# Setup semaphores renamed across all five engine programs, and an unused parameter dropped from a helper

A Trainium2 kernel in raw Bass, reviewed for correctness before it was run.

## The reference

~~~python
import numpy as np
import jax
import jax.numpy as jnp
def _softmax(x, axis=-1):
    return jax.nn.softmax(x, axis=axis)
def _gelu(x):
    return jax.nn.gelu(x, approximate=True)
def _silu(x):
    return jax.nn.silu(x)
def _sigmoid(x):
    return jax.nn.sigmoid(x)
def _layernorm(x, axis=-1, eps=1e-05):
    m = jnp.mean(x, axis=axis, keepdims=True)
    v = jnp.var(x, axis=axis, keepdims=True)
    return (x - m) / jnp.sqrt(v + eps)
def _scatter_add(tgt, idx, src, axis=0):
    return tgt.at[idx].add(src)
def _segment_sum(src, seg, n):
    return jax.ops.segment_sum(src, seg, n)
kernel_name = 'mk_seq_preln_d1_jaxref_r4_77cb8c'
def setup_inputs(seed: int=0):
    np.random.seed(seed)
    _w = jnp.asarray
    def _L0_attn_setup():
        import jax, jax.numpy as jnp
        import numpy as np
        BLOCK = 64
        EPS = 1e-06
        def _silu(x):
            return x * jax.nn.sigmoid(x)
        key = jax.random.key(seed)
        k1, k2, k3, k4 = jax.random.split(key, 4)
        embed_dim, hidden_dim = (512, 512)
        b, n, h = (2, 1024, 16)
        x = jax.random.normal(k1, (b, n, embed_dim), dtype=jnp.float32)
        slope_rate = jax.random.uniform(k2, (h, 1, 1), dtype=jnp.float32, minval=0.01, maxval=1.0)
        W_qkvu = jax.random.normal(k3, (4 * hidden_dim, embed_dim), dtype=jnp.float32) / np.sqrt(embed_dim)
        W_out = jax.random.normal(k4, (embed_dim, hidden_dim), dtype=jnp.float32) / np.sqrt(hidden_dim)
        return {'x': x, 'slope_rate': slope_rate, 'W_qkvu': W_qkvu, 'W_out': W_out}
    _L0_attn_in = _L0_attn_setup()
    def _L0_ffn_setup():
        import jax, jax.numpy as jnp
        import numpy as np
        HIDDEN = 512
        INTER = 1408
        B, S = (2, 512)
        def _ternary(key, shape):
            return jax.random.randint(key, shape, -1, 2).astype(jnp.float32)
        key = jax.random.key(seed)
        ks = jax.random.split(key, 7)
        x = jax.random.normal(ks[0], (B, S, HIDDEN), dtype=jnp.float32)
        gate_w = _ternary(ks[1], (INTER, HIDDEN))
        up_w = _ternary(ks[2], (INTER, HIDDEN))
        down_w = _ternary(ks[3], (HIDDEN, INTER))
        gate_s = jax.random.uniform(ks[4], (INTER,), minval=0.01, maxval=0.1, dtype=jnp.float32)
        up_s = jax.random.uniform(ks[5], (INTER,), minval=0.01, maxval=0.1, dtype=jnp.float32)
        down_s = jax.random.uniform(ks[6], (HIDDEN,), minval=0.01, maxval=0.1, dtype=jnp.float32)
        return {'x': x, 'gate_w': gate_w, 'up_w': up_w, 'down_w': down_w, 'gate_s': gate_s, 'up_s': up_s, 'down_s': down_s}
    _L0_ffn_in = _L0_ffn_setup()
    _d = {'L0_attn_x': _L0_attn_in['x'], 'L0_attn_slope_rate': _L0_attn_in['slope_rate'], 'L0_attn_W_qkvu': _L0_attn_in['W_qkvu'], 'L0_attn_W_out': _L0_attn_in['W_out'], 'L0_ffn_gate_w': _L0_ffn_in['gate_w'], 'L0_ffn_up_w': _L0_ffn_in['up_w'], 'L0_ffn_down_w': _L0_ffn_in['down_w'], 'L0_ffn_gate_s': _L0_ffn_in['gate_s'], 'L0_ffn_up_s': _L0_ffn_in['up_s'], 'L0_ffn_down_s': _L0_ffn_in['down_s']}
    _x0 = _d['L0_attn_x']
    _d['L0_attn_x'] = jax.random.normal(jax.random.fold_in(jax.random.key(seed), 1), (4, 1024, 512), dtype=_x0.dtype)
    del _x0
    return _d
def reference(L0_attn_x, L0_attn_slope_rate, L0_attn_W_qkvu, L0_attn_W_out, L0_ffn_gate_w, L0_ffn_up_w, L0_ffn_down_w, L0_ffn_gate_s, L0_ffn_up_s, L0_ffn_down_s):
    def _L0_attn_ref(x, slope_rate, W_qkvu, W_out):
        import jax, jax.numpy as jnp
        import numpy as np
        BLOCK = 64
        EPS = 1e-06
        def _silu(x):
            return x * jax.nn.sigmoid(x)
        b, n, embed_dim = x.shape
        h = slope_rate.shape[0]
        hidden_dim = W_qkvu.shape[0] // 4
        d = hidden_dim // h
        NB = n // BLOCK
        qkvu = x @ W_qkvu.T
        q, k, v, u = jnp.split(qkvu, 4, axis=-1)
        def to_heads(t):
            return t.reshape(b, n, h, d).transpose(0, 2, 1, 3)
        q = _silu(to_heads(q))
        k = _silu(to_heads(k))
        v = to_heads(v)
        s = slope_rate
        arr = jnp.arange(1, BLOCK + 1, dtype=x.dtype)
        q_decay = jnp.exp(-s * arr[:, None])
        k_decay = jnp.exp(-s * (BLOCK - arr[:, None]))
        idx = arr[:, None] - arr[None, :]
        diag_decay = jnp.exp(jnp.where(idx >= 0, -s * idx, -jnp.inf))
        block_decay = jnp.exp(-s * BLOCK)
        def blk(t):
            return t.reshape(b, h, NB, BLOCK, d).transpose(2, 0, 1, 3, 4)
        qb, kb, vb = (blk(q), blk(k), blk(v))
        def step(kv, inp):
            qi, ki, vi = inp
            qkv_none_diag = jnp.einsum('bhmd,bhde->bhme', qi * q_decay, kv)
            qk = jnp.einsum('bhmd,bhsd->bhms', qi, ki) * diag_decay
            qkv_diag = jnp.einsum('bhms,bhse->bhme', qk, vi)
            kv_new = block_decay * kv + jnp.einsum('bhsd,bhse->bhde', ki * k_decay, vi)
            return (kv_new, qkv_none_diag + qkv_diag)
        kv0 = jnp.zeros((b, h, d, d), dtype=jnp.float32)
        _, outs = jax.lax.scan(step, kv0, (qb, kb, vb))
        o = outs.transpose(1, 2, 0, 3, 4).reshape(b, h, n, d)
        o = o.transpose(0, 2, 1, 3).reshape(b, n, hidden_dim)
        o = o * jax.lax.rsqrt(jnp.mean(o * o, axis=-1, keepdims=True) + EPS)
        o = u * o
        return o @ W_out.T
    def _L0_ffn_ref(x, gate_w, up_w, down_w, gate_s, up_s, down_s):
        import jax, jax.numpy as jnp
        import numpy as np
        HIDDEN = 512
        INTER = 1408
        B, S = (2, 512)
        def _ternary(key, shape):
            return jax.random.randint(key, shape, -1, 2).astype(jnp.float32)
        b, s, h = x.shape
        xf = x.reshape(b * s, h)
        g = jnp.einsum('th,ih->ti', xf, gate_w) * gate_s
        u = jnp.einsum('th,ih->ti', xf, up_w) * up_s
        hdn = jax.nn.silu(g) * u
        out = jnp.einsum('ti,hi->th', hdn, down_w) * down_s
        return out.reshape(b, s, -1)
    x = L0_attn_x
    x = x + _L0_attn_ref(_layernorm(x, axis=-1), L0_attn_slope_rate, L0_attn_W_qkvu, L0_attn_W_out)
    x = x + _L0_ffn_ref(_layernorm(x, axis=-1), L0_ffn_gate_w, L0_ffn_up_w, L0_ffn_down_w, L0_ffn_gate_s, L0_ffn_up_s, L0_ffn_down_s)
    return x
_drawn_inputs = setup_inputs
def setup_inputs(seed=0):
    import zlib
    import numpy as np
    out = dict(_drawn_inputs(seed))
    spreads = {}
    factors = {}
    for name, (base, spread) in spreads.items():
        noise = np.random.default_rng([zlib.crc32(name.encode()), seed]).standard_normal(out[name].shape)
        drawn = base * np.exp(spread * noise) if base else spread * noise
        out[name] = jnp.asarray(drawn.astype(out[name].dtype))
    for name, factor in factors.items():
        out[name] = (out[name] * factor).astype(out[name].dtype)
    return out
~~~

## The kernel before

This version passed the check below.

Parts that the change does not touch are left out, as marked.

~~~python
from contextlib import ExitStack
import concourse.bass as bass
from concourse import mybir
F32 = mybir.dt.float32
F16 = mybir.dt.float16
I32 = mybir.dt.int32
ALU = mybir.AluOpType
ACT = mybir.ActivationFunctionType
AX_X = mybir.AxisListType.X
P = 128
B, T, D = 4, 1024, 512
H, DH = 16, 32
HPG = P // DH
HG = H // HPG
DC = D // P
FF = 1408
FC = FF // P
C = 128
NC = T // C
TB = 2
GT = TB * C
NG = B * T // GT
LN_EPS, RMS_EPS = 1e-5, 1e-6
X_UP = 2.0 ** 10
W_UP = 2.0 ** 14
XW_DOWN = 1.0 / (X_UP * W_UP)
TINY = 2.0 ** -30
EXPONENT = 0x7F800000
MAGNITUDE = 0x7FFFFFFF
RSQRT_SEED = float(0x5F3759DF)
C_IDENT, C_BLOCK, C_REV, C_KEEP = 0, P, 2 * P, 2 * P + 1
N_CONST = C_KEEP + NG
S_REL, S_MASK, S_POS, S_HEAD = (i * P for i in range(4))
N_SETUP = 4 * P
RAW_RING = 8
RING = [("kt", 0, 0), ("down", 0, -1), ("ln1", 0, 1), ("ln1", 1, 1), ("st", 0, 0), ("kt", 1, 0),
# ... lines 37 to 39 left out
PER = {"kt": 2, "down": 2, "st": 2, "ln1": 2, "ln2": 2, "q": 2, "k": 2, "ms": 1, "v": 2, "wo": 2, "u": 2, "gu": FC}
NBANK = 3
SCORES_AT, MS_AT = 2, 7
assert RING[RING.index(("down", 1, -1)) + 1][0] == "ms"
def build_program(nc, x, slope, w_qkvu, w_out, gate_w, up_w, down_w, gate_s, up_s, down_s, consts, setup_consts, out):
    with ExitStack() as ctx:
        def sb(name, shape, dt=F32):
            return ctx.enter_context(nc.sbuf_tensor(name, [P] + shape, dt))
        def sem(name):
            return ctx.enter_context(nc.semaphore(name))
# ... lines 50 to 127 left out
        main = [ctx.enter_context(nc.psum_tensor(f"main{i}", [P, 512], F32)) for i in range(NBANK)]
        sc_ps = [ctx.enter_context(nc.psum_tensor(f"scores{i}", [P, HG * C], F32)) for i in range(HPG)]
        o_ps = ctx.enter_context(nc.psum_tensor("o_ps", [P, HG * C], F32))
# ... lines 131 to 135 left out
        pe_scores, pe_o = sem("pe_scores"), sem("pe_o")
        freed = {k: sem(f"{k}_read") for k in PER}
        q_dec_done, probs_done = sem("q_dec_done"), sem("probs_done")
        o_read, o_sq_done, o_sq_sum = sem("o_read"), sem("o_sq_done"), sem("o_sq_sum")
        ln1_hi, ln2_hi, g_hi = sem("ln1_hi"), sem("ln2_hi"), sem("g_hi")
        ln_done = [sem("ln1_done"), sem("ln2_done")]
        ou_done, g_done, g_lo = sem("ou_done"), sem("g_done"), sem("g_lo")
        rms_chain, g_chain = sem("rms_chain"), sem("g_chain")
        ln_chain = [sem("ln1_chain"), sem("ln2_chain")]
        st_chain, st_done, y_chain, d_chain = sem("st_chain"), sem("st_done"), sem("y_chain"), sem("d_chain")
        res_added, final = sem("res_added"), sem("final")
        silu_done, h32_done, h_hi, h_lo = sem("silu_done"), sem("h32_done"), sem("h_hi"), sem("h_lo")
        x_loaded, res_loaded, stored = sem("x_loaded"), sem("res_loaded"), sem("stored")
        c_loaded, small_loaded = sem("c_loaded"), sem("small_loaded")
        w_loaded = [sem(f"w_loaded{i}") for i in range(RAW_RING)]
        wd_loaded = [sem(f"wd_loaded{i}") for i in range(DC)]
        act_tables, sc_ready = sem("act_tables"), sem("sc_ready")
        s_chain, p_scaled, p_pe, p_hi, p_lo, p_inv = (sem(n) for n in
                                              ("s_chain", "p_scaled", "p_pe", "p_hi", "p_lo", "p_inv"))
        p_mult, tables_done, slopes_ready = sem("p_mult"), sem("tables_done"), sem("slopes_ready")
        s_pe, row_made, row_copied = sem("s_pe"), sem("row_made"), sem("row_copied")
        free_sem = dict(freed)
        free_sem["gu"] = h32_done
        def present(i, off, kind="body"):
            return not isinstance(i, int) or 0 <= i + off < NG
        def val(kind, i, off, idx):
            return (i + off) * PER[kind] + idx + 1
        def bank_free(eng, k, i):
            j, body = k, i
            for _ in range(2 * len(RING)):
                j -= 1
                if j < 0:
                    j, body = len(RING) - 1, body - 1
                kind, idx, off = RING[j]
                if isinstance(body, int) and body < -1:
                    return
                if j % NBANK == k % NBANK and present(body, off):
                    eng.wait_ge(free_sem[kind], val(kind, body, off, idx))
                    return
        def over(eng, body, last_off=1):
            body(-1)
            body(0)
# ... lines 178 to 181 left out
        SOURCES = {"q": (w_qkvu, wq_t, pw_q, 16, 4), "g": (gate_w, wg_t, pw_g, FC, 4), "u": (up_w, wu_t, pw_u, FC, 4),
                   "o": (w_out, wo_t, pw_o, DC, 4), "d": (down_w, wd_t, pw_d, DC, 1)}
        ORDER = (("q", 0), ("q", 4), ("q", 8), ("q", 12), ("g", 0), ("g", 4), ("o", 0), ("g", 8),
                 ("u", 0), ("u", 4), ("u", 8)) + tuple(("d", t) for t in range(DC))
        GROUPS = [(n,) + SOURCES[n][0:3] + (t0, min(SOURCES[n][4], SOURCES[n][3] - t0)) for n, t0 in ORDER]
        FIRST = {n: [g[0] for g in GROUPS].index(n) for n in "qguod"}
        TILES_BEFORE = [sum(g[5] for g in GROUPS[:gi]) for gi in range(len(GROUPS) + 1)]
        SETS = [(gi, t, b0, min(4, (FC if g[0] == "d" else DC) - b0)) for gi, g in enumerate(GROUPS)
                for t in range(g[5]) for b0 in range(0, FC if g[0] == "d" else DC, 4)]
        SETS_BEFORE = [sum(1 for s in SETS if s[0] < gi) for gi in range(len(GROUPS) + 1)]
        TABLES = (("v", DC), ("u", DC), ("o", DC), ("h", FC), ("d", DC))
        ROUNDS = {n: sum(-(-m // 4) for _, m in TABLES[:t + 1]) for t, (n, _) in enumerate(TABLES)}
# ... lines 194 to 200 left out
        def raw_loaded(eng, gi, t):
            name, t0 = GROUPS[gi][0], GROUPS[gi][4]
            n = TILES_BEFORE[gi] + t
            if name == "d":
                eng.wait_ge(wd_loaded[t0], 16)
            else:
                eng.wait_ge(w_loaded[n % RAW_RING], 16 * (n // RAW_RING + 1))
        def is_body(i, n):
            return isinstance(i, int) and i == n
# ... lines 210 to 213 left out
        def _(sp):
            sp.dma_start(x_in[:], x_v[:, :, 0, :]).then_inc(x_loaded, 16)
            def load_tile(n):
                gi = max(g for g in range(len(GROUPS)) if TILES_BEFORE[g] <= n)
                row = (GROUPS[gi][4] + n - TILES_BEFORE[gi]) * P
                sp.dma_start(ring_raw[:, n % RAW_RING, :], GROUPS[gi][1][row:row + P, :]).then_inc(w_loaded[n % RAW_RING], 16)
            for n in range(4):
                load_tile(n)
            sp.dma_start(cst[:], consts).then_inc(c_loaded, 16)
            sp.dma_start(slope_row[0:1, :], slope.rearrange("h a b -> (a b) h")).then_inc(c_loaded, 16)
            sp.dma_start(slope_hg[0:HPG, :], slope.rearrange("(g j) a b -> j (g a b)", j=HPG),
                         allow_slow_non_contiguous=True).then_inc(c_loaded, 16)
            sp.dma_start(scst, setup_consts).then_inc(c_loaded, 16)
            for n in range(4, RAW_RING):
                load_tile(n)
            sp.dma_start(ffn_s[:, 0, :], gate_s.rearrange("(c p) -> p c", p=P),
                         allow_slow_non_contiguous=True).then_inc(small_loaded, 16)
            sp.dma_start(ffn_s[:, 1, :], up_s.rearrange("(c p) -> p c", p=P),
                         allow_slow_non_contiguous=True).then_inc(small_loaded, 16)
            sp.dma_start(down_sc[:], down_s.rearrange("(c p) -> p c", p=P),
                         allow_slow_non_contiguous=True).then_inc(small_loaded, 16)
            sp.dma_start(x_res[:], x_v[:, :, 0, :]).then_inc(res_loaded, 16)
            for n in range(RAW_RING, TILES_BEFORE[FIRST["d"]]):
                if n == 2 * RAW_RING:
                    sp.wait_ge(pe["ln1"], TB)
                    sp.dma_start(x_in[:], x_v[:, :, 1, :]).then_inc(x_loaded, 16)
                sp.wait_ge(p_pe, n - RAW_RING + 1)
                load_tile(n)
            def load_down(t):
                sp.dma_start(raw_tile(FIRST["d"] + t, 0), down_w[t * P:(t + 1) * P, :]).then_inc(wd_loaded[t], 16)
            def body(i):
                if is_body(i, 0):
                    sp.wait_ge(p_pe, SETS_BEFORE[FIRST["d"]])
                    sp.wait_ge(tables_done, 1)
                    load_down(0)
                    load_down(1)
                if present(i, 2) and not is_body(i, -1):
                    sp.wait_ge(pe["ln1"], TB * (i + 1) + TB)
                    sp.dma_start(x_in[:], x_v[:, :, i + 2, :]).then_inc(x_loaded, 16)
                if present(i, -1):
                    sp.wait_ge(final, TB * (i - 1) + TB)
                    sp.dma_start(out_v[:, :, i - 1, :], x2[:]).then_inc(stored, 16)
                if is_body(i, 0):
                    sp.wait_ge(g_lo, TB)
                    load_down(2)
                    load_down(3)
                if present(i, 1) and not is_body(i, -1):
                    sp.wait_ge(pe["ln2"], TB * i + TB)
                    sp.dma_start(x_res[:], x_v[:, :, i + 1, :]).then_inc(res_loaded, 16)
            over(sp, body, 2)
            sp.wait_ge(stored, 16 * NG)
        @block.tensor
        def _(te):
            te.wait_ge(c_loaded, 64)
            te.wait_ge(s_chain, 1)
            nc.tensor.matmul(o_ps[:, 0:H], ones[0:1, :], slope_row[0:1, :], start=True, stop=True)
            nc.tensor.matmul(o_ps[:, H:H + HG], scst[0:HPG, S_HEAD:S_HEAD + P], slope_hg[0:HPG, :],
                             start=True, stop=True, skip_group_check=True).then_inc(s_pe, 1)
            rounds = [0]
            def row_table(src, cols, banks=(o_ps,)):
                for n, c0 in enumerate(range(0, cols, 4)):
                    if len(banks) == 1 and rounds[0]:
                        te.wait_ge(row_copied, rounds[0])
                    for c in range(min(4, cols - c0)):
                        last = nc.tensor.matmul(banks[n][:, c * P:(c + 1) * P],
                                                src[:, c0 + c:c0 + c + 1].to_broadcast([P, P]), ident,
                                                start=True, stop=True, skip_group_check=True)
                    last.then_inc(row_made, 1)
                    rounds[0] += 1
            def transpose_rows(gi):
                for n in sets_of(gi):
                    _, t, b0, nb = SETS[n]
                    te.wait_ge(p_scaled, TILES_BEFORE[gi] + t + 1)
                    if n >= HPG:
                        te.wait_ge(p_lo, n - HPG + 1)
                    if n == SETS_BEFORE[FIRST["d"]]:
                        te.wait_ge(probs_done, TB)
                    for b in range(nb):
                        last = nc.tensor.transpose(sc_ps[n % HPG][:, b * P:(b + 1) * P],
                                                   raw_tile(gi, t)[:, (b0 + b) * P:(b0 + b + 1) * P], ident)
                    last.then_inc(p_pe, 1)
            def setup_before(k, i):
                kind, idx = RING[k][0:2]
                if is_body(i, -1) and idx == 0 and kind in ("q", "k", "v", "u"):
                    g = {"q": 0, "k": 1, "v": 2, "u": 3}[kind]
                    if g == 0:
                        transpose_rows(0)
                    if kind == "v":
                        te.wait_ge(sc_ready, 3)
                        te.wait_ge(slopes_ready, 1)
                        row_table(sc_qk[:, 8:12], DC)
                    transpose_rows(g + 1)
                    if kind == "v":
                        te.wait_ge(p_inv, 4)
                        row_table(pw_q[:, 12:16], DC)
                    te.wait_ge(p_lo, SETS_BEFORE[g + 1])
                if is_body(i, 0):
                    if (kind, idx) == ("ms", 0):
                        transpose_rows(FIRST["d"])
                    if (kind, idx) == ("ln2", 0):
                        transpose_rows(FIRST["d"] + 1)
                    if (kind, idx) == ("gu", 4):
                        transpose_rows(FIRST["d"] + 2)
                    if (kind, idx) == ("gu", 8):
                        transpose_rows(FIRST["d"] + 3)
            TERMS = ((0, 0), (0, 1), (1, 0))
            def feature_major(ps, w, a, o0):
                for c in range(DC):
                    for n, (s, m) in enumerate(TERMS):
                        last = nc.tensor.matmul(ps, w[s][:, c, o0:o0 + P], a[m][:, c, :],
                                                start=(c == 0 and n == 0), stop=(c == DC - 1 and n == 2))
                return last
            def token_major(ps, a, b, w, o0, chunks, part=None):
                for c in part or range(chunks):
                    for n, (s, m) in enumerate(TERMS):
# ... lines 329 to 331 left out
            def use(k, i):
# ... lines 333 to 343 left out
                elif kind in ("ln1", "ln2"):
                    n = 0 if kind == "ln1" else 1
                    te.wait_ge(ln_done[n], TB * (i + off) + idx + 1)
                    for c in range(DC):
                        last = nc.tensor.transpose(ps[:, c * P:(c + 1) * P], (x_in, x_res)[n][:, idx, c * P:(c + 1) * P],
# ... lines 349 to 423 left out
            def body(i):
                for k, (kind, idx, off) in enumerate(RING):
# ... lines 426 to 430 left out
                    if (kind, idx) == ("kt", 0):
                        scores(0, i, range(HG // 2 if present(i, -1) else HG))
                    if (kind, idx) == ("kt", 1):
                        scores(1, i, range(HG // 2))
                    if (kind, idx) == ("q", 0):
                        scores(1, i, range(HG // 2, HG))
                    if k == 0 and is_body(i, 0):
                        te.wait_ge(sc_ready, 4)
                        te.wait_ge(row_copied, ROUNDS["o"])
                        te.wait_ge(freed["v"], TB)
                        te.wait_ge(freed["u"], 2)
                        row_table(h_unit, FC, (o_ps, main[1], main[2]))
                        te.wait_ge(row_copied, ROUNDS["h"])
                if is_body(i, -1):
                    for g in range(FIRST["g"] + 1, FIRST["d"]):
                        transpose_rows(g)
                        if g == FIRST["o"]:
                            te.wait_ge(p_inv, g + 1)
                            row_table(pw_o, DC)
                    te.wait_ge(p_lo, SETS_BEFORE[FIRST["d"]])
                if is_body(i, 0):
                    te.wait_ge(sc_ready, 5)
                    te.wait_ge(o_read, TB)
                    row_table(pw_d, DC)
                    te.wait_ge(row_copied, ROUNDS["d"])
                    te.wait_ge(p_lo, len(SETS))
            over(te, body)
        @block.scalar
        def _(act):
            def decay_tables(part):
                if part == 0:
                    act.wait_ge(slopes_ready, 1)
                for j in ((0, 1), (2, 3), ())[part]:
                    for g in range(HG):
                        h = g * HPG + j
                        nc.scalar.activation(decay[:, j, g, :], rel, ACT.Exp, scale=nslope[:, h:h + 1])
                if part == 2:
                    for g in range(HG):
                        nc.scalar.activation(q_decay[:, g, :], scst[:, S_POS:S_POS + P], ACT.Exp,
                                             scale=nslope[:, H + g:H + g + 1])
                    nc.scalar.activation(chunk_decay[:], nslope[:, H:H + HG], ACT.Exp, scale=float(C))
                    nc.scalar.activation(k_decay[:], nslope[:, 0:H], ACT.Exp,
                                         scale=cst[:, C_REV:C_REV + 1]).then_inc(act_tables, 1)
            rounds = [0]
            def copy_table(dst, cols, banks=(o_ps,), scale=1.0):
                for n, c0 in enumerate(range(0, cols, 4)):
                    m = min(4, cols - c0)
                    rounds[0] += 1
                    act.wait_ge(row_made, rounds[0])
                    nc.scalar.activation(dst[:, c0 * P:(c0 + m) * P], banks[n % len(banks)][:, 0:m * P], ACT.Copy,
                                         scale=scale).then_inc(row_copied, 1)
            def hi_parts(gi):
                _, _, dst, _, t0, _ = GROUPS[gi]
                for n in sets_of(gi):
                    _, t, b0, nb = SETS[n]
                    act.wait_ge(p_pe, n + 1)
                    o0 = (t0 + t) * P
                    nc.scalar.activation(dst[0][:, b0:b0 + nb, o0:o0 + P],
                                         sc_ps[n % HPG][:, 0:nb * P].rearrange("p (b o) -> p b o", b=nb),
                                         ACT.Copy, scale=W_UP).then_inc(p_hi, 1)
            def body(i):
                def product_silus(kind):
                    if not present(i, 1):
                        return
                    dst, base = (q_t, 0) if kind == "q" else (k_t, 4)
                    if is_body(i, -1):
                        if kind == "q":
                            hi_parts(0)
                        hi_parts(1 if kind == "q" else 2)
                        act.wait_ge(sc_ready, 1 if kind == "q" else 2)
                    for idx in range(2):
                        k = RING.index((kind, idx, 1))
                        act.wait_ge(pe[kind], val(kind, i, 1, idx))
                        if idx == 0 and not (isinstance(i, int) and i < 0):
                            act.wait_ge(pe_scores, TB * i + TB)
                            act.wait_ge(q_dec_done, TB * i + TB)
                        for half in range(2):
                            c = 2 * idx + half
# ... lines 509 to 511 left out
                def output_out(b):
                    act.wait_ge(pe_o, TB * i + b + 1)
                    ops = o_ps[:].rearrange("p (g t) -> p g t", g=HG)
                    if b == 0 and not (isinstance(i, int) and i == 0):
                        act.wait_ge(g_lo, TB * i)
                    nc.scalar.activation(o_t[:, :, b * C:(b + 1) * C], ops, ACT.Copy).then_inc(o_read, 1)
                if present(i, 1):
                    for t in range(TB):
                        act.wait_ge(pe["ln1"], val("ln1", i, 1, t))
                        if t == 0 and not (isinstance(i, int) and i < 0):
                            act.wait_ge(pe["u"], val("u", i, 0, 1))
                        k = RING.index(("ln1", t, 1))
                        nc.scalar.activation(xn_t[0][:, :, t * C:(t + 1) * C],
                                             main[k % NBANK][:].rearrange("p (c t) -> p c t", c=DC),
                                             ACT.Copy, scale=X_UP).then_inc(ln1_hi, 1)
                if present(i, 0):
                    output_out(0)
                product_silus("q")
                if present(i, 0):
                    output_out(1)
                    act.wait_ge(pe_o, TB * i + TB)
                    act.wait_ge(o_read, TB * i + TB)
                    nc.scalar.activation(o_sq, o_t, ACT.Square).then_inc(o_sq_done, 1)
                if is_body(i, 0):
                    hi_parts(FIRST["d"])
                if present(i, 0):
                    for b in range(TB):
                        tok = slice(b * C, (b + 1) * C)
                        act.wait_ge(g_done, TB * i + b + 1)
                        if b == 0 and not (isinstance(i, int) and i == 0):
                            act.wait_ge(pe["gu"], val("gu", i, -1, FC - 1))
                        nc.scalar.activation(g_t[0][:, :, tok], o_t[:, :, tok], ACT.Copy).then_inc(g_hi, 1)
                product_silus("k")
                if is_body(i, -1):
# ... lines 546 to 551 left out
                def u_out(idx):
                    if not present(i, 1):
                        return
                    k = RING.index(("u", idx, 1))
                    act.wait_ge(pe["u"], val("u", i, 1, idx))
                    if idx == 0 and not (isinstance(i, int) and i < 0):
                        act.wait_ge(ou_done, i + 1)
                    nc.scalar.activation(u_t[:, 2 * idx:2 * idx + 2, :],
                                         main[k % NBANK][:].rearrange("p (h t) -> p h t", h=2),
                                         ACT.Copy, scale=XW_DOWN).then_inc(freed["u"], 1)
                u_out(0)
                if is_body(i, -1):
# ... lines 564 to 573 left out
                if present(i, 0):
                    for t in range(TB):
                        k = RING.index(("ln2", t, 0))
                        act.wait_ge(pe["ln2"], val("ln2", i, 0, t))
                        if t == 0:
                            act.wait_ge(pe["wo"], val("wo", i, 0, 1))
                        nc.scalar.activation(g_t[0][:, :, t * C:(t + 1) * C],
                                             main[k % NBANK][:].rearrange("p (c t) -> p c t", c=DC),
                                             ACT.Copy, scale=X_UP).then_inc(ln2_hi, 1)
                if not is_body(i, -1):
                    u_out(1)
                if present(i, 0):
                    if is_body(i, 0):
                        act.wait_ge(sc_ready, 4)
                    def hidden_hi(c):
                        act.wait_ge(h32_done, i * FC + c + 1)
                        if c == 0 and not (isinstance(i, int) and i == 0):
                            act.wait_ge(pe["down"], val("down", i, -1, 1))
                        nc.scalar.activation(h_t[0][:, c, :], h32[:, c % 2, :], ACT.Copy).then_inc(h_hi, 1)
                    for c in range(FC):
                        k = RING.index(("gu", c, 0))
                        act.wait_ge(pe["gu"], val("gu", i, 0, c))
                        nc.scalar.activation(silu_g[:, c % 2, :], main[k % NBANK][:, 0:GT], ACT.Silu,
                                             scale=sc_gate[:, c:c + 1]).then_inc(silu_done, 1)
                        if c >= 1:
                            hidden_hi(c - 1)
                        if is_body(i, 0) and c in (3, 7):
                            hi_parts(FIRST["d"] + 2 + c // 7)
                    hidden_hi(FC - 1)
                if is_body(i, 0):
                    copy_table(d_row, DC)
            over(act, body)
        @block.vector
        def _(dve):
            ts, tt, stt = nc.vector.tensor_scalar, nc.vector.tensor_tensor, nc.vector.scalar_tensor_tensor
            count = [0]
            def link(ins):
                count[0] += 1
                ins.then_inc(s_chain, 1)
                dve.wait_ge(s_chain, count[0])
            nc.vector.memset(state[:], 0.0)
            link(nc.vector.memset(ones[:], 1.0))
            def lo_parts(gi):
                _, _, dst, _, t0, _ = GROUPS[gi]
                for n in sets_of(gi):
                    _, t, b0, nb = SETS[n]
                    o0 = (t0 + t) * P
                    dve.wait_ge(p_hi, n + 1)
                    stt(dst[1][:, b0:b0 + nb, o0:o0 + P],
                        sc_ps[n % HPG][:, 0:nb * P].rearrange("p (b o) -> p b o", b=nb), W_UP,
                        dst[0][:, b0:b0 + nb, o0:o0 + P], ALU.mult, ALU.subtract).then_inc(p_lo, 1)
            def power_of_two(dst, src, inv):
                link(ts(dst, src, TINY, None, ALU.max))
                link(ts(dst.bitcast(I32), dst.bitcast(I32), EXPONENT, None, ALU.bitwise_and))
                return nc.vector.reciprocal(inv, dst)
            def row_scales(gi):
                name, _, _, pw, t0, tiles = GROUPS[gi]
                for t in range(tiles):
                    if name in "od":
                        dve.wait_ge(p_mult, t0 + t + 1 + (DC if name == "d" else 0))
                    else:
                        raw_loaded(dve, gi, t)
                    last = nc.vector.tensor_reduce(small[:, 3, t:t + 1], raw_tile(gi, t), axis=AX_X, op=ALU.max,
                                                   apply_absolute_value=True)
                link(last)
                if gi >= 2:
                    dve.wait_ge(p_scaled, TILES_BEFORE[gi - 1])
                power_of_two(pw[:, t0:t0 + tiles], small[:, 3, 0:tiles], small[:, 4 + gi % 2, 0:tiles]).then_inc(p_inv, 1)
            def decay_tables():
                dve.wait_ge(s_pe, 1)
                ts(nslope[:], o_ps[:, 0:H + HG], -1.0, None, ALU.mult).then_inc(slopes_ready, 1)
            def decay_mask():
                dve.wait_ge(act_tables, 1)
                tt(decay[:].rearrange("p j g m -> p (j g) m"), decay[:].rearrange("p j g m -> p (j g) m"),
                   mask.unsqueeze(1).to_broadcast([P, H, C]), ALU.mult).then_inc(tables_done, 1)
            def qkv_scales(g):
                ts(sc_qk[:, 4 * g:4 * g + 4], pw_q[:, 4 * g:4 * g + 4], XW_DOWN, None, ALU.mult).then_inc(sc_ready, 1)
            def ffn_scale_powers():
                dve.wait_ge(small_loaded, 48)
                for s in range(2):
                    link(ts(small[:, s, :].bitcast(I32), ffn_s[:, s, :].bitcast(I32), MAGNITUDE, None, ALU.bitwise_and))
                    link(power_of_two(small[:, s, :], small[:, s, :], small[:, 6 + s, :]))
            def ffn_scales():
                link(tt(small[:, 2, :], small[:, 0, :], small[:, 1, :], ALU.mult))
                link(tt(small[:, 2, :], small[:, 2, :], pw_g[:], ALU.mult))
                link(stt(h_unit[:], small[:, 2, :], 2.0 ** 7, pw_u[:], ALU.mult, ALU.mult))
                link(stt(sc_gate[:], pw_g[:], XW_DOWN, ffn_s[:, 0, :], ALU.mult, ALU.mult))
                link(nc.vector.reciprocal(small[:, 2, :], pw_g[:]))
                link(tt(small[:, 2, :], small[:, 2, :], small[:, 6, :], ALU.mult))
                link(tt(small[:, 2, :], small[:, 2, :], small[:, 7, :], ALU.mult))
                stt(sc_up[:], small[:, 2, :], XW_DOWN * 2.0 ** -7, ffn_s[:, 1, :], ALU.mult, ALU.mult).then_inc(sc_ready, 1)
            class Chain:
                def __init__(self, s, n, per):
                    self.s, self.n, self.per, self.k = s, n, per, 0
                def __call__(self, ins):
                    self.k += 1
                    ins.then_inc(self.s, 1)
                    dve.wait_ge(self.s, self.n * self.per + self.k)
                def end(self):
# ... lines 673 to 676 left out
            def rsqrt_steps(link, y, y0, t, vv):
                for n in range(3):
# ... lines 679 to 681 left out
                    link(stt(y, t, 1.5, before, ALU.add, ALU.mult))
            def layer_norm(which, src, dst, n, last):
                link = Chain(ln_chain[which], n, 14)
                st, m = stats[:, which], mv[:, which]
# ... lines 686 to 695 left out
                for b in range(TB):
                    ts(dst[:, b, :], src[:, b, :], m[:, b, 0:1], y[:, b:b + 1],
                       ALU.subtract, ALU.mult).then_inc(ln_done[which], 1)
            def k_decayed(b, i):
                k = RING.index(("kt", b, 0))
# ... lines 701 to 710 left out
            def weigh(b, i):
                dve.wait_ge(pe_scores, TB * i + b + 1)
                if b == 0 and is_body(i, 0):
                    dve.wait_ge(tables_done, 1)
                if not (isinstance(i, int) and i == 0) or b > 0:
                    dve.wait_ge(pe_o, TB * i + b)
# ... lines 717 to 747 left out
            def down_added(b, i):
# ... lines 749 to 752 left out
                tt(x2[:, b, :], x2[:, b, :], y_tmp[:], ALU.add).then_inc(final, 1)
            def token_parts(kind, dst, hi, i, off, t):
                k = RING.index((kind, t, off))
                dve.wait_ge(hi, val(kind, i, off, t))
                stt(dst[1][:, :, t * C:(t + 1) * C], main[k % NBANK][:].rearrange("p (c t) -> p c t", c=DC), X_UP,
                    dst[0][:, :, t * C:(t + 1) * C], ALU.mult, ALU.subtract).then_inc(freed[kind], 1)
            def v_out(idx, i):
                if not present(i, 1):
# ... lines 761 to 765 left out
                if is_body(i, -1):
                    dve.wait_ge(row_copied, ROUNDS["v"])
                tt(v[:, idx, :], main[k % NBANK][:], v_row[:], ALU.mult).then_inc(freed["v"], 1)
            def body(i):
                if present(i, 0):
                    k_decayed(0, i)
# ... lines 772 to 839 left out
                if present(i, 0):
                    for b in range(TB):
                        tok = slice(b * C, (b + 1) * C)
                        dve.wait_ge(g_hi, TB * i + b + 1)
                        tt(g_t[1][:, :, tok], o_t[:, :, tok], g_t[0][:, :, tok], ALU.subtract).then_inc(g_lo, 1)
                    if is_body(i, NG - 1):
                        down_out(1, i)
# ... lines 847 to 877 left out
                if is_body(i, -1):
# ... lines 879 to 883 left out
                    decay_mask()
                    dve.wait_ge(row_copied, ROUNDS["o"])
                if is_body(i, 0):
                    lo_parts(FIRST["d"] + 1)
                if present(i, 0):
                    for t in range(TB):
                        token_parts("ln2", g_t, ln2_hi, i, 0, t)
                    def hidden_lo(c):
                        dve.wait_ge(h_hi, i * FC + c + 1)
                        tt(h_t[1][:, c, :], h32[:, c % 2, :], h_t[0][:, c, :], ALU.subtract).then_inc(h_lo, 1)
                    for c in range(FC):
                        k = RING.index(("gu", c, 0))
# ... lines 896 to 902 left out
                        if is_body(i, 0):
# ... lines 904 to 908 left out
                            if c == 8:
                                lo_parts(FIRST["d"] + 3)
                    hidden_lo(FC - 1)
                if is_body(i, 0):
                    stt(pw_d[:], pw_d[:], 1.0 / W_UP, down_sc[:], ALU.mult, ALU.mult).then_inc(sc_ready, 1)
                    dve.wait_ge(row_copied, ROUNDS["d"])
            over(dve, body)
        @block.gpsimd
        def _(pool):
            def column_scales(gi):
                name, tiles = GROUPS[gi][0], GROUPS[gi][5]
                pool.wait_ge(row_copied, ROUNDS["u" if name == "o" else "h"])
                for t in range(tiles):
                    raw_loaded(pool, gi, t)
                    nc.gpsimd.tensor_tensor(raw_tile(gi, t), raw_tile(gi, t), u_row if name == "o" else h_row[:],
                                            ALU.mult).then_inc(p_mult, 1)
            for gi, (name, _, _, _, t0, tiles) in enumerate(GROUPS):
                if gi + 1 == FIRST["o"]:
                    column_scales(FIRST["o"])
                if name == "d":
                    column_scales(gi)
                pool.wait_ge(p_inv, gi + 1)
                for t in range(tiles):
                    nc.gpsimd.tensor_scalar(raw_tile(gi, t), raw_tile(gi, t), small[:, 4 + gi % 2, t:t + 1], 1.0,
                                            ALU.mult, ALU.mult).then_inc(p_scaled, 1)
NAMES = {"L0_attn_x": "x", "L0_attn_slope_rate": "slope", "L0_attn_W_qkvu": "w_qkvu", "L0_attn_W_out": "w_out",
         "L0_ffn_gate_w": "gate_w", "L0_ffn_up_w": "up_w", "L0_ffn_down_w": "down_w",
         "L0_ffn_gate_s": "gate_s", "L0_ffn_up_s": "up_s", "L0_ffn_down_s": "down_s"}
def kernel(**inputs):
    import numpy as np
    import concourse.bacc as bacc
    from concourse.bass_utils import run_bass_kernel_spmd
    nc = bacc.Bacc("TRN2", target_bir_lowering=False, num_devices=1)
    arrays = {}
    for name, short in NAMES.items():
        arrays[f"in_{short}"] = np.ascontiguousarray(inputs[name])
    pos = np.arange(P)
# ... lines 946 to 957 left out
    aps = {n: nc.dram_tensor(n, a.shape, mybir.dt.from_np(a.dtype), kind="ExternalInput").ap()
           for n, a in arrays.items()}
    out = nc.dram_tensor("out", (B, T, D), F32, kind="ExternalOutput").ap()
# ... lines 961 to 965 left out
~~~

## The change

The change gives the weight-preparation semaphores names that say what each one counts: rows scaled, rows transposed, high and low parts written, columns scaled, scales ready, slopes spread, and the setup chain. It also drops the `kind="body"` parameter of `present`, which the function body never reads. The instruction streams, counts and wait values are meant to stay as they were.

~~~diff
--- before.py
+++ after.py
@@ -149,15 +149,15 @@
         c_loaded, small_loaded = sem("c_loaded"), sem("small_loaded")
         w_loaded = [sem(f"w_loaded{i}") for i in range(RAW_RING)]
         wd_loaded = [sem(f"wd_loaded{i}") for i in range(DC)]
         act_tables, sc_ready = sem("act_tables"), sem("sc_ready")
-        s_chain, p_scaled, p_pe, p_hi, p_lo, p_inv = (sem(n) for n in
-                                              ("s_chain", "p_scaled", "p_pe", "p_hi", "p_lo", "p_inv"))
-        p_mult, tables_done, slopes_ready = sem("p_mult"), sem("tables_done"), sem("slopes_ready")
-        s_pe, row_made, row_copied = sem("s_pe"), sem("row_made"), sem("row_copied")
+        setup_chain, scales_ready, rows_scaled = sem("setup_chain"), sem("scales_ready"), sem("rows_scaled")
+        rows_transposed, weights_hi, weights_lo = sem("rows_transposed"), sem("weights_hi"), sem("weights_lo")
+        columns_scaled, tables_done, slopes_ready = sem("columns_scaled"), sem("tables_done"), sem("slopes_ready")
+        slopes_spread, row_made, row_copied = sem("slopes_spread"), sem("row_made"), sem("row_copied")
         free_sem = dict(freed)
         free_sem["gu"] = h32_done
-        def present(i, off, kind="body"):
+        def present(i, off):
             return not isinstance(i, int) or 0 <= i + off < NG
         def val(kind, i, off, idx):
             return (i + off) * PER[kind] + idx + 1
         def bank_free(eng, k, i):
@@ -236,15 +236,15 @@
             for n in range(RAW_RING, TILES_BEFORE[FIRST["d"]]):
                 if n == 2 * RAW_RING:
                     sp.wait_ge(pe["ln1"], TB)
                     sp.dma_start(x_in[:], x_v[:, :, 1, :]).then_inc(x_loaded, 16)
-                sp.wait_ge(p_pe, n - RAW_RING + 1)
+                sp.wait_ge(rows_transposed, n - RAW_RING + 1)
                 load_tile(n)
             def load_down(t):
                 sp.dma_start(raw_tile(FIRST["d"] + t, 0), down_w[t * P:(t + 1) * P, :]).then_inc(wd_loaded[t], 16)
             def body(i):
                 if is_body(i, 0):
-                    sp.wait_ge(p_pe, SETS_BEFORE[FIRST["d"]])
+                    sp.wait_ge(rows_transposed, SETS_BEFORE[FIRST["d"]])
                     sp.wait_ge(tables_done, 1)
                     load_down(0)
                     load_down(1)
                 if present(i, 2) and not is_body(i, -1):
@@ -264,12 +264,12 @@
             sp.wait_ge(stored, 16 * NG)
         @block.tensor
         def _(te):
             te.wait_ge(c_loaded, 64)
-            te.wait_ge(s_chain, 1)
+            te.wait_ge(setup_chain, 1)
             nc.tensor.matmul(o_ps[:, 0:H], ones[0:1, :], slope_row[0:1, :], start=True, stop=True)
             nc.tensor.matmul(o_ps[:, H:H + HG], scst[0:HPG, S_HEAD:S_HEAD + P], slope_hg[0:HPG, :],
-                             start=True, stop=True, skip_group_check=True).then_inc(s_pe, 1)
+                             start=True, stop=True, skip_group_check=True).then_inc(slopes_spread, 1)
             rounds = [0]
             def row_table(src, cols, banks=(o_ps,)):
                 for n, c0 in enumerate(range(0, cols, 4)):
                     if len(banks) == 1 and rounds[0]:
@@ -282,17 +282,17 @@
                     rounds[0] += 1
             def transpose_rows(gi):
                 for n in sets_of(gi):
                     _, t, b0, nb = SETS[n]
-                    te.wait_ge(p_scaled, TILES_BEFORE[gi] + t + 1)
+                    te.wait_ge(rows_scaled, TILES_BEFORE[gi] + t + 1)
                     if n >= HPG:
-                        te.wait_ge(p_lo, n - HPG + 1)
+                        te.wait_ge(weights_lo, n - HPG + 1)
                     if n == SETS_BEFORE[FIRST["d"]]:
                         te.wait_ge(probs_done, TB)
                     for b in range(nb):
                         last = nc.tensor.transpose(sc_ps[n % HPG][:, b * P:(b + 1) * P],
                                                    raw_tile(gi, t)[:, (b0 + b) * P:(b0 + b + 1) * P], ident)
-                    last.then_inc(p_pe, 1)
+                    last.then_inc(rows_transposed, 1)
             def setup_before(k, i):
                 kind, idx = RING[k][0:2]
                 if is_body(i, -1) and idx == 0 and kind in ("q", "k", "v", "u"):
                     g = {"q": 0, "k": 1, "v": 2, "u": 3}[kind]
@@ -303,11 +303,11 @@
                         te.wait_ge(slopes_ready, 1)
                         row_table(sc_qk[:, 8:12], DC)
                     transpose_rows(g + 1)
                     if kind == "v":
-                        te.wait_ge(p_inv, 4)
+                        te.wait_ge(scales_ready, 4)
                         row_table(pw_q[:, 12:16], DC)
-                    te.wait_ge(p_lo, SETS_BEFORE[g + 1])
+                    te.wait_ge(weights_lo, SETS_BEFORE[g + 1])
                 if is_body(i, 0):
                     if (kind, idx) == ("ms", 0):
                         transpose_rows(FIRST["d"])
                     if (kind, idx) == ("ln2", 0):
@@ -444,17 +444,17 @@
                 if is_body(i, -1):
                     for g in range(FIRST["g"] + 1, FIRST["d"]):
                         transpose_rows(g)
                         if g == FIRST["o"]:
-                            te.wait_ge(p_inv, g + 1)
+                            te.wait_ge(scales_ready, g + 1)
                             row_table(pw_o, DC)
-                    te.wait_ge(p_lo, SETS_BEFORE[FIRST["d"]])
+                    te.wait_ge(weights_lo, SETS_BEFORE[FIRST["d"]])
                 if is_body(i, 0):
                     te.wait_ge(sc_ready, 5)
                     te.wait_ge(o_read, TB)
                     row_table(pw_d, DC)
                     te.wait_ge(row_copied, ROUNDS["d"])
-                    te.wait_ge(p_lo, len(SETS))
+                    te.wait_ge(weights_lo, len(SETS))
             over(te, body)
         @block.scalar
         def _(act):
             def decay_tables(part):
@@ -482,13 +482,13 @@
             def hi_parts(gi):
                 _, _, dst, _, t0, _ = GROUPS[gi]
                 for n in sets_of(gi):
                     _, t, b0, nb = SETS[n]
-                    act.wait_ge(p_pe, n + 1)
+                    act.wait_ge(rows_transposed, n + 1)
                     o0 = (t0 + t) * P
                     nc.scalar.activation(dst[0][:, b0:b0 + nb, o0:o0 + P],
                                          sc_ps[n % HPG][:, 0:nb * P].rearrange("p (b o) -> p b o", b=nb),
-                                         ACT.Copy, scale=W_UP).then_inc(p_hi, 1)
+                                         ACT.Copy, scale=W_UP).then_inc(weights_hi, 1)
             def body(i):
                 def product_silus(kind):
                     if not present(i, 1):
                         return
@@ -608,40 +608,40 @@
             ts, tt, stt = nc.vector.tensor_scalar, nc.vector.tensor_tensor, nc.vector.scalar_tensor_tensor
             count = [0]
             def link(ins):
                 count[0] += 1
-                ins.then_inc(s_chain, 1)
-                dve.wait_ge(s_chain, count[0])
+                ins.then_inc(setup_chain, 1)
+                dve.wait_ge(setup_chain, count[0])
             nc.vector.memset(state[:], 0.0)
             link(nc.vector.memset(ones[:], 1.0))
             def lo_parts(gi):
                 _, _, dst, _, t0, _ = GROUPS[gi]
                 for n in sets_of(gi):
                     _, t, b0, nb = SETS[n]
                     o0 = (t0 + t) * P
-                    dve.wait_ge(p_hi, n + 1)
+                    dve.wait_ge(weights_hi, n + 1)
                     stt(dst[1][:, b0:b0 + nb, o0:o0 + P],
                         sc_ps[n % HPG][:, 0:nb * P].rearrange("p (b o) -> p b o", b=nb), W_UP,
-                        dst[0][:, b0:b0 + nb, o0:o0 + P], ALU.mult, ALU.subtract).then_inc(p_lo, 1)
+                        dst[0][:, b0:b0 + nb, o0:o0 + P], ALU.mult, ALU.subtract).then_inc(weights_lo, 1)
             def power_of_two(dst, src, inv):
                 link(ts(dst, src, TINY, None, ALU.max))
                 link(ts(dst.bitcast(I32), dst.bitcast(I32), EXPONENT, None, ALU.bitwise_and))
                 return nc.vector.reciprocal(inv, dst)
             def row_scales(gi):
                 name, _, _, pw, t0, tiles = GROUPS[gi]
                 for t in range(tiles):
                     if name in "od":
-                        dve.wait_ge(p_mult, t0 + t + 1 + (DC if name == "d" else 0))
+                        dve.wait_ge(columns_scaled, t0 + t + 1 + (DC if name == "d" else 0))
                     else:
                         raw_loaded(dve, gi, t)
                     last = nc.vector.tensor_reduce(small[:, 3, t:t + 1], raw_tile(gi, t), axis=AX_X, op=ALU.max,
                                                    apply_absolute_value=True)
                 link(last)
                 if gi >= 2:
-                    dve.wait_ge(p_scaled, TILES_BEFORE[gi - 1])
-                power_of_two(pw[:, t0:t0 + tiles], small[:, 3, 0:tiles], small[:, 4 + gi % 2, 0:tiles]).then_inc(p_inv, 1)
+                    dve.wait_ge(rows_scaled, TILES_BEFORE[gi - 1])
+                power_of_two(pw[:, t0:t0 + tiles], small[:, 3, 0:tiles], small[:, 4 + gi % 2, 0:tiles]).then_inc(scales_ready, 1)
             def decay_tables():
-                dve.wait_ge(s_pe, 1)
+                dve.wait_ge(slopes_spread, 1)
                 ts(nslope[:], o_ps[:, 0:H + HG], -1.0, None, ALU.mult).then_inc(slopes_ready, 1)
             def decay_mask():
                 dve.wait_ge(act_tables, 1)
                 tt(decay[:].rearrange("p j g m -> p (j g) m"), decay[:].rearrange("p j g m -> p (j g) m"),
@@ -920,18 +920,18 @@
                 pool.wait_ge(row_copied, ROUNDS["u" if name == "o" else "h"])
                 for t in range(tiles):
                     raw_loaded(pool, gi, t)
                     nc.gpsimd.tensor_tensor(raw_tile(gi, t), raw_tile(gi, t), u_row if name == "o" else h_row[:],
-                                            ALU.mult).then_inc(p_mult, 1)
+                                            ALU.mult).then_inc(columns_scaled, 1)
             for gi, (name, _, _, _, t0, tiles) in enumerate(GROUPS):
                 if gi + 1 == FIRST["o"]:
                     column_scales(FIRST["o"])
                 if name == "d":
                     column_scales(gi)
-                pool.wait_ge(p_inv, gi + 1)
+                pool.wait_ge(scales_ready, gi + 1)
                 for t in range(tiles):
                     nc.gpsimd.tensor_scalar(raw_tile(gi, t), raw_tile(gi, t), small[:, 4 + gi % 2, t:t + 1], 1.0,
-                                            ALU.mult, ALU.mult).then_inc(p_scaled, 1)
+                                            ALU.mult, ALU.mult).then_inc(rows_scaled, 1)
 NAMES = {"L0_attn_x": "x", "L0_attn_slope_rate": "slope", "L0_attn_W_qkvu": "w_qkvu", "L0_attn_W_out": "w_out",
          "L0_ffn_gate_w": "gate_w", "L0_ffn_up_w": "up_w", "L0_ffn_down_w": "down_w",
          "L0_ffn_gate_s": "gate_s", "L0_ffn_up_s": "up_s", "L0_ffn_down_s": "down_s"}
 def kernel(**inputs):
~~~

## The check

The check is the build for the chip, then a run in the instruction-level simulator with its race detector on. The run must end, and the outputs must be finite and agree with the reference within bounds. The ways it can end:

A. it passes
B. a data race: two accesses to the same memory (SBUF, PSUM or DRAM) that nothing orders, a PSUM bank conflict among them
C. a semaphore race: a wait that different increments can meet, or an increment or clear that is not ordered with a wait and can change what the wait sees
D. deadlock or hang: instructions wait on each other for ever, whether the build finds the cycle, the simulator stops, or the run times out
E. NaN or inf turns up in an output or on the way
F. wrong values: finite, but they differ from the reference by more than the check allows
G. a read of memory that was never written or still holds another tile's data, or an access out of bounds
H. the build refuses the kernel: no space, an operand or instruction that the hardware rules do not allow, or a check of the builder such as low-precision accumulation
I. the chip stops the program with an error

## The review, before the run

The diff adds no instruction, buffer or wait and moves none. What can break is a swapped name, a missed use, a caller of the old `present` signature, a name collision, or the semaphore budget.

**Mapping, taken from the uses**
- `p_pe` becomes `rows_transposed`. TensorE increments it in `transpose_rows`. SP waits on it twice, and ScalarE waits in `hi_parts` for `n + 1`.
- `p_hi` becomes `weights_hi`. The ScalarE copy increments it and `lo_parts` waits for `n + 1`.
- `p_lo` becomes `weights_lo`. The Vector `stt` increments it. TensorE waits for `n - HPG + 1`, `SETS_BEFORE[g + 1]`, `SETS_BEFORE[FIRST["d"]]` and `len(SETS)`.
- `p_scaled` becomes `rows_scaled`. GpSimd increments it; TensorE waits in `transpose_rows` and Vector in `row_scales`.
- `p_inv` becomes `scales_ready`. The reciprocal in `row_scales` increments it. TensorE waits for 4 and `g + 1`, GpSimd for `gi + 1`.
- `p_mult` becomes `columns_scaled`, `s_pe` becomes `slopes_spread`, and `s_chain` becomes `setup_chain`, each on both the increment and the wait side.

No pair is crossed. `scales_ready` sits close to `sc_ready` and `slopes_ready`, but every `sc_ready` wait (1 to 5) is unchanged, and each `p_inv` site became `scales_ready`.

**Counts**
- The groups are four q, g0, g4, o, g8, three u and four d, which makes 15. `scales_ready` therefore reaches 15, and GpSimd's last wait is 15. TensorE's wait at `FIRST["o"]` = 6 is for 7.
- Tiles before d are 16 + 11 + 11 + 4 = 42. Each of these has one set, and each d tile has three (4 + 4 + 3 blocks), so there are 54 sets.
- `rows_transposed` reaches 54. SP's ring reload waits for at most 41 - 8 + 1 = 34, and its `down` gate waits for 42. Both are reachable before any d transpose is needed.
- `weights_lo` reaches 54, which equals `len(SETS)`.
- `columns_scaled` reaches 4 for o and 8 with d. The Vector waits run 1 to 4, then 5 to 8.
- `rows_scaled` reaches 46. The last transpose waits for 42 + 3 + 1 = 46.
- `setup_chain` still gets its first increment from the `ones` memset, which TensorE's wait for 1 needs.

**Buffers and banks**
- The `sc_ps[n % HPG]` banks are still protected by the transpose, high-part and low-part triple, with reuse gated on `weights_lo`.
- The raw ring slot is still reloaded only after its transposes, through `rows_transposed`.
- The two alternating rows of `small` holding inverses are still gated by `dve.wait_ge(rows_scaled, TILES_BEFORE[gi - 1])`.
- The race detector therefore sees the same ordering edges as in the passing version.

**Semaphore allocation**
- The old block made 12 semaphores: six from the generator, then three and three. The new one makes 3 + 3 + 3 + 3 = 12, so the budget is unchanged.
- Allocation order shifts for some of them, but no code shown depends on a semaphore's index.
- The new strings match none of the semaphore or tensor names visible. `rows_scaled` and `columns_scaled` differ from the functions `row_scales` and `column_scales`, so nothing is shadowed.

**`present`**
- The body uses only `i` and `off`. Every visible call passes two arguments, including `present(body, off)` in `bank_free`.

**Shapes, dtypes, numerics, initialisation**
- No operand, scale or access pattern changes, so finite values and accuracy match the earlier version.

**Least trusted place**
The elided lines deserve the least trust, mainly the Vector `body` setup calls and the TensorE ring loop. A leftover `p_inv` or `p_lo`, or a three-argument `present`, would stop the program while it is being built. The visible structure makes that unlikely. Many uses of these semaphores are inside `row_scales`, `lo_parts`, `hi_parts`, `transpose_rows`, `column_scales` and `link`, and the bodies call those helpers. Every occurrence in the shown source is converted.

Chances: A 95%, B 0.5%, C 0.5%, D 1%, E 0.3%, F 0.4%, G 0.3%, H 1.8%, I 0.2%.

Forecast: A

## The result

The version passed the check.

## Why

The change renames eight semaphores and removes a parameter that `present` never read. Every instruction, wait value and increment in the printed hunks stands where it stood in the version that had already passed. It holds because each new name replaces exactly one old name on both the increment side and the wait side.

**Score banks during weight preparation.** TensorE transposes into `sc_ps[n % HPG]`, with `HPG` = 4. ScalarE then reads the bank under `act.wait_ge(rows_transposed, n + 1)`, and Vector reads it under `dve.wait_ge(weights_hi, n + 1)`. TensorE transposes set n into the bank only after `te.wait_ge(weights_lo, n - HPG + 1)`, which means the low part of set n - 4 is done. Had `weights_hi` been written in that last wait, the transpose could overwrite the bank while Vector still read it (not run).

**Raw ring.** SP reloads a slot under `sp.wait_ge(rows_transposed, n - RAW_RING + 1)`. Before the down groups each tile is one set, so tile n waits until tile n - 8 has been transposed. The last such load is n = 41 and waits for 34. With `rows_scaled` there, the load could overwrite a tile that TensorE had not yet transposed (not run).

**Inverse scales in `small`.** Row `4 + gi % 2` was last read by GpSimd for group gi - 2. The line `dve.wait_ge(rows_scaled, TILES_BEFORE[gi - 1])` counts every tile through that group. GpSimd reads the new inverse only after `pool.wait_ge(scales_ready, gi + 1)`.

**A close pair of names.** `scales_ready` and `sc_ready` differ by little.
- TensorE waits `te.wait_ge(scales_ready, 4)` before `row_table(pw_q[:, 12:16], DC)`, which needs the fourth q group.
- By then 16 sets have been transposed, so SP can load tiles only up to n = 23. The u tiles start at 31.
- The fourth increment of `sc_ready` comes from `ffn_scales`, which reads `pw_u`. If its call follows the u groups (the call is not printed), writing `sc_ready` there would have been a deadlock (not run).

**Totals.**
- `scales_ready` reaches 15, one per group.
- `rows_scaled` reaches 46, one per tile.
- `rows_transposed`, `weights_hi` and `weights_lo` each reach 54: 42 sets before the down groups, plus 12 for them.
- `columns_scaled` reaches 8.
- The largest waits, such as `te.wait_ge(weights_lo, len(SETS))`, equal these totals.

**Names and allocation.** The block makes 12 semaphores before and after, so the count is unchanged. The allocation order moves: the counter for ready scales was sixth and is now second. No printed line depends on that order.

The pass also bears on the omitted lines. An old name, or a third argument to `present`, in any omitted line that is executed would have raised a Python error during the build. The evidence does not show how any crossed name would be reported, since no such run is printed.

## On a chip

No chip run is shown. From the code, the change leaves the instructions and wait values alone and, beyond the names and the unused parameter, shifts only which semaphore is allocated when, so what remains open on hardware is what was open for the earlier version. The Trainium skill, page "PSUM — Partial Sum Buffer", says a bank collision raises an error and can corrupt data on silicon, so the score-bank ordering would still have to hold there.

## The review in hindsight

The forecast was right. The deciding step was to treat the diff as a mapping and follow each old name to every increment and wait, ending in "No pair is crossed." It also singled out `scales_ready` as close to `sc_ready` and `slopes_ready` and checked those sites.

The totals were then worked out independently: 15 groups, 46 tiles and 54 sets, compared with the largest waits. That would have exposed a crossed name that leaves a wait asking for more than its counter ever reaches. It would not show a smaller wait on the wrong counter, such as SP's ring reload waiting for 34 on `rows_scaled`, which reaches 46, and it would not separate `rows_transposed`, `weights_hi` and `weights_lo`, which all reach 54. In those cases the who-increments, who-waits list did the work.

It rightly placed its remaining doubt in the omitted lines and said how a leftover name would show. No real flaw stands out.

## What to carry to other kernels

When a change only renames semaphores, list for each one the engine that increments it and every wait on it, before and after, and confirm the pairs match. Compare final counts with the largest waits, but do not rely on totals alone: here three counters all end at 54 and only the roles tell them apart. Give extra care to new names that resemble existing ones, and confirm that the number of semaphores allocated has not grown.
